# Start-up rescheduled: finer-grained input loads with separate semaphores, and the low-part remainder and first score product moved from GpSimd to VectorE

A Trainium2 kernel in raw Bass, reviewed for correctness before it was run.

## The reference

~~~python
import numpy as np
import jax
import jax.numpy as jnp
def _softmax(x, axis=-1):
    return jax.nn.softmax(x, axis=axis)
def _gelu(x):
    return jax.nn.gelu(x, approximate=True)
def _silu(x):
    return jax.nn.silu(x)
def _sigmoid(x):
    return jax.nn.sigmoid(x)
def _layernorm(x, axis=-1, eps=1e-05):
    m = jnp.mean(x, axis=axis, keepdims=True)
    v = jnp.var(x, axis=axis, keepdims=True)
    return (x - m) / jnp.sqrt(v + eps)
def _scatter_add(tgt, idx, src, axis=0):
    return tgt.at[idx].add(src)
def _segment_sum(src, seg, n):
    return jax.ops.segment_sum(src, seg, n)
kernel_name = 'mk_adj_resnorm_d2_adj_r2_8384bf'
def setup_inputs(seed: int=0):
    np.random.seed(seed)
    _w = jnp.asarray
    def _rec_inputs():
        import jax
        import jax.numpy as jnp
        _gk = jax.random.key(seed)
        x = -0.0005207 + 1.001 * jax.random.normal(jax.random.fold_in(_gk, 1), (8, 2048, 64), jnp.float32)
        _w = (1.0 + jnp.arange(2048, dtype=jnp.float32)) ** (-0.5)
        _w = _w / _w.mean()
        _pij = jnp.clip(0.00390625 * _w[:, None] * _w[None, :], 0.0, 1.0)
        _a = jax.random.uniform(jax.random.fold_in(_gk, 2), (2048, 2048)) < _pij
        adj = _a.astype(jnp.int32)
        return (x, adj)
    x, adj = _rec_inputs()
    def _L0_gnn_setup():
        import jax, jax.numpy as jnp
        import numpy as np
        B, N, FIN, FOUT = (8, 2048, 64, 64)
        NEG_SLOPE = 0.01
        key = jax.random.key(seed)
        k1, k2, k3, k4, k5 = jax.random.split(key, 5)
        inp = jax.random.normal(k1, (B, N, FIN), dtype=jnp.float32)
        adj = jax.random.randint(k2, (N, N), 0, 2, dtype=jnp.int32)
        W_w = jax.random.normal(k3, (FOUT, FIN), dtype=jnp.float32) * (1.0 / np.sqrt(FIN))
        W_b = jax.random.normal(k4, (FOUT,), dtype=jnp.float32) * 0.01
        a = jax.random.normal(k5, (2 * FOUT, N), dtype=jnp.float32) * (1.414 / np.sqrt(2 * FOUT + N))
        return {'inp': inp, 'adj': adj, 'W_w': W_w, 'W_b': W_b, 'a': a}
    _L0_gnn_all = _L0_gnn_setup()
    _L0_gnn_in = {k: v for k, v in _L0_gnn_all.items() if k in ('W_w', 'W_b', 'a')}
    del _L0_gnn_all
    def _L1_gnn_setup():
        import jax, jax.numpy as jnp
        import numpy as np
        NEG = -1e+16
        LN_EPS = 1e-05
        def _gat_layer(h, mask, b):
            scores = jnp.einsum('...nd,...md->...nm', h, h)
            scores = jnp.where(mask, scores, NEG)
            attn = jax.nn.softmax(scores, axis=-1)
            return jnp.einsum('...nm,...md->...nd', attn, h) + b
        key = jax.random.key(seed)
        ks = jax.random.split(key, 6)
        B, N, C, H, D = (8, 1024, 64, 4, 64)
        x = jax.random.normal(ks[0], (B, N, C), dtype=jnp.float32)
        graph = jax.random.randint(ks[1], (N, N), 0, 2, dtype=jnp.int32)
        bnd_h = float(np.sqrt(6.0 / (C + D)))
        Wh = jax.random.uniform(ks[2], (H, D, C), jnp.float32, -bnd_h, bnd_h)
        bh = jnp.zeros((H, D), jnp.float32)
        bnd_o = float(np.sqrt(6.0 / (H * D + D)))
        Wo = jax.random.uniform(ks[3], (D, H * D), jnp.float32, -bnd_o, bnd_o)
        bo = jnp.zeros((D,), jnp.float32)
        gamma = jnp.ones((D,), jnp.float32)
        beta = jnp.zeros((D,), jnp.float32)
        return {'x': x, 'graph': graph, 'Wh': Wh, 'bh': bh, 'Wo': Wo, 'bo': bo, 'gamma': gamma, 'beta': beta}
    _L1_gnn_all = _L1_gnn_setup()
    _L1_gnn_in = {k: v for k, v in _L1_gnn_all.items() if k in ('Wh', 'bh', 'Wo', 'bo', 'gamma', 'beta')}
    del _L1_gnn_all
    return {'x': x, 'adj': adj, 'L0_gnn_W_w': _L0_gnn_in['W_w'], 'L0_gnn_W_b': _L0_gnn_in['W_b'], 'L0_gnn_a': _L0_gnn_in['a'], 'L1_gnn_Wh': _L1_gnn_in['Wh'], 'L1_gnn_bh': _L1_gnn_in['bh'], 'L1_gnn_Wo': _L1_gnn_in['Wo'], 'L1_gnn_bo': _L1_gnn_in['bo'], 'L1_gnn_gamma': _L1_gnn_in['gamma'], 'L1_gnn_beta': _L1_gnn_in['beta']}
def reference(x, adj, L0_gnn_W_w, L0_gnn_W_b, L0_gnn_a, L1_gnn_Wh, L1_gnn_bh, L1_gnn_Wo, L1_gnn_bo, L1_gnn_gamma, L1_gnn_beta):
    import jax
    import jax.numpy as jnp
    def _L0_gnn_ref(inp, adj, W_w, W_b, a):
        import jax, jax.numpy as jnp
        import numpy as np
        B, N, FIN, FOUT = (8, 2048, 64, 64)
        NEG_SLOPE = 0.01
        h = jnp.einsum('bnf,of->bno', inp, W_w) + W_b
        h = h.at[:, 0, :].set(0.0)
        mask = (adj[1:, :] > 0).astype(h.dtype)
        neigh = jnp.einsum('ji,bjf->bif', mask, h[:, :N - 1, :])
        s = jnp.einsum('bif,fi->bi', h, a[:FOUT]) + jnp.einsum('bif,fi->bi', neigh, a[FOUT:])
        s = s.at[:, 0].set(0.0)
        hsum = h.sum(axis=1)
        h_prime = s[:, :, None] * hsum[:, None, :]
        return jnp.where(h_prime >= 0, h_prime, NEG_SLOPE * h_prime)
    def _L1_gnn_ref(x, graph, Wh, bh, Wo, bo, gamma, beta):
        import jax, jax.numpy as jnp
        import numpy as np
        NEG = -1e+16
        LN_EPS = 1e-05
        def _gat_layer(h, mask, b):
            scores = jnp.einsum('...nd,...md->...nm', h, h)
            scores = jnp.where(mask, scores, NEG)
            attn = jax.nn.softmax(scores, axis=-1)
            return jnp.einsum('...nm,...md->...nd', attn, h) + b
        B, N, C = x.shape
        H, D, _ = Wh.shape
        mask = graph + jnp.eye(N, dtype=graph.dtype) > 0
        h = jnp.einsum('bnc,hdc->bhnd', x, Wh)
        out_h = _gat_layer(h, mask[None, None], bh[None, :, None, :])
        cat = jnp.transpose(out_h, (0, 2, 1, 3)).reshape(B, N, H * D)
        z = jax.nn.leaky_relu(cat, negative_slope=0.2)
        h2 = jnp.einsum('bnk,dk->bnd', z, Wo)
        out2 = _gat_layer(h2, mask[None], bo)
        z2 = jax.nn.leaky_relu(out2, negative_slope=0.2)
        mu = jnp.mean(z2, axis=-1, keepdims=True)
        var = jnp.mean(jnp.square(z2 - mu), axis=-1, keepdims=True)
        out = (z2 - mu) * jax.lax.rsqrt(var + LN_EPS) * gamma + beta
        return out
    x = _layernorm(x + _L0_gnn_ref(x, adj, L0_gnn_W_w, L0_gnn_W_b, L0_gnn_a), axis=-1)
    x = _layernorm(x + _L1_gnn_ref(x, adj, L1_gnn_Wh, L1_gnn_bh, L1_gnn_Wo, L1_gnn_bo, L1_gnn_gamma, L1_gnn_beta), axis=-1)
    return x
_drawn_inputs = setup_inputs
def setup_inputs(seed=0):
    import zlib
    import numpy as np
    out = dict(_drawn_inputs(seed))
    spreads = {'L1_gnn_bh': (0.0, 0.1),
     'L1_gnn_bo': (0.0, 0.1),
     'L1_gnn_gamma': (1.0, 0.2),
     'L1_gnn_beta': (0.0, 0.1)}
    factors = {}
    for name, (base, spread) in spreads.items():
        noise = np.random.default_rng([zlib.crc32(name.encode()), seed]).standard_normal(out[name].shape)
        drawn = base * np.exp(spread * noise) if base else spread * noise
        out[name] = jnp.asarray(drawn.astype(out[name].dtype))
    for name, factor in factors.items():
        out[name] = (out[name] * factor).astype(out[name].dtype)
    return out
~~~

## The kernel before

This version passed the check below.

Parts that the change does not touch are left out, as marked.

~~~python
from contextlib import ExitStack, contextmanager
import concourse.bass as bass
from concourse import mybir
ALU = mybir.AluOpType
ACT = mybir.ActivationFunctionType
AX = mybir.AxisListType
F32 = mybir.dt.float32
F16 = mybir.dt.float16
BF16 = mybir.dt.bfloat16
I32 = mybir.dt.int32
U32 = mybir.dt.uint32
P = 128
B, N, D = 8, 2048, 64
H = 4
NT = N // P
BD = B * D
BANK = 512
SCALE = 32768.0
MASKED_SCORE = 1e16
EPS = 1e-5
LAYER1 = B * H
INSTANCES = LAYER1 + B
OPERAND_DMAS = 4
G = 4
UNITS = B * NT // G
FLUSH = 8
NORM_FLUSH = 9
LOG_SCALE = 10.397207708399179
HALF = NT // 2 * D
def build(nc, x, adj, w0, b0, a, wh, bh, wo, bo, gamma, beta, out):
    ctx = ExitStack()
    with ctx:
        def sb(name, shape, dt):
            return ctx.enter_context(nc.sbuf_tensor(name, shape, dt))
        def dram(name, shape, dt):
            return nc.dram_tensor(name, shape, dt, kind="Internal").ap()
        made = {}
        def sem(name):
            if name not in made:
                made[name] = ctx.enter_context(nc.semaphore(name))
# ... lines 41 to 99 left out
        ps = ctx.enter_context(nc.psum_tensor("ps", [P, 8, BANK], F32))
        block = ctx.enter_context(nc.Block())
        def pair(ap):
            return ap.rearrange("p (b c) -> p b c", c=D)
        def unrolled(eng, step, first, count, pause=None, whole=False):
            second = first == LAYER1
            def run(i, p, fresh=False):
# ... lines 107 to 130 left out
        def strided(eng, first, end, by):
            with eng.Fori(first // by, end // by) as i:
                yield i * by
        def col(ap, i, w=1):
            return ap[:, i * w:(i + 1) * w] if isinstance(i, int) else ap[:, bass.ts(i, w)]
        def gate(eng, name):
# ... lines 137 to 176 left out
        def centred(i):
            return a_work[i % 2][:, 2, :] if i // 2 % 2 == 0 else work2[:, i % 2, :]
        def adj_tile(k):
            return (k + 1) % NT
        def adjacent(t, i):
            return mask[:, t * N + i * P:t * N + (i + 1) * P]
        def high_bank(half):
            return ps[:, 4 + half, :].bitcast(BF16)
# ... lines 185 to 198 left out
        def over_features(ap):
            return ap.rearrange("p (t o) -> p t o", o=1).to_broadcast([P, NT, D])
        def parameter(k):
            return rows[:, k:k + 1, :].to_broadcast([P, NT, D])
        def x1_of(b):
            return col(xs, b, NT * D)
        def y_of(b):
            return (hi_lo[:, 0].bitcast(F32), lo_hi[:, 0].bitcast(F32), v_parts[:, 0].bitcast(F32), operands[:, 2, 1].bitcast(F32),
                    hi_lo[:, 1].bitcast(F32), lo_hi[:, 1].bitcast(F32), outs[:, 0], outs[:, 1])[b]
        def sum_of(b):
            return ps[:, 2 * b:2 * b + 2, :].rearrange("p a n -> p (a n)") if b < 4 else x1_of(b)
        def ln_of(k, b):
            return ln[:, k, b * NT:(b + 1) * NT]
        def squares(b):
            return scores[:, 0, b % 2 * NT * D:(b % 2 + 1) * NT * D]
        def group_at(back, lag, second):
            if back(lag) and back(lag)[2] % 4 == 3:
                old, held, tt = back(lag)
                return old, held, tt // 4, (old - (LAYER1 if second else 0)) * 4 + tt // 4 + 1
            return None
        def group_bank(k):
            return ps[:, 6 + k % 2, 0:4 * D]
        def group_out(held, k):
            return outs[:, held, k * 4 * D:(k + 1) * 4 * D]
        def group_squares(k):
            return operands[:, 2, 0, k % 2 * 8 * D:(k % 2 + 1) * 8 * D].bitcast(F32)
        def over_four(ap):
            return ap.rearrange("p (t o) -> p t o", o=1).to_broadcast([P, 4, D])
        def once(eng, made, n):
            eng.wait_ge(sem(f"n_{made}"), n)
        @block.sync
        def _(sp):
            sp.dma_start(w_nat[0:D, 0:D], w0).then_inc(sem("weights_loaded"), 16)
            sp.dma_start(w_nat[:, D:3 * D].rearrange("p (k c) -> p k c", k=2),
                         wh.rearrange("(k h) d c -> (h d) k c", k=2)).then_inc(sem("weights_loaded"), 16)
            sp.dma_start(w_nat[0:D, 3 * D:7 * D], wo).then_inc(sem("weights_loaded"), 16)
            sp.dma_start(bh_rows[:, :, :].rearrange("p h d -> p (h d)"),
                         bh.rearrange("h d -> (h d)").rearrange("(o n) -> o n", o=1).to_broadcast([P, H * D])).then_inc(sem("weights_loaded"), 16)
            sp.dma_start(a_in, a).then_inc(sem("weights_loaded"), 16)
            sp.wait_ge(sem("twice_cleared"), 1)
            for k in range(2):
                sp.dma_start(w0_twice[k * D:(k + 1) * D, k * D:(k + 1) * D], w0).then_inc(sem("weights_loaded"), 16)
                sp.dma_start(w0_twice[k * D:(k + 1) * D, P + k:P + k + 1], b0.rearrange("(c o) -> c o", o=1)).then_inc(sem("weights_loaded"), 16)
            for k, row in enumerate((b0, bo, gamma, beta)):
                sp.dma_start(rows[:, k, :], row.rearrange("(o c) -> o c", o=1).to_broadcast([P, D])).then_inc(sem("weights_loaded"), 16)
            def load_x(half):
                for b in range(B):
                    w = slice(half * NT // 2 * D, (half + 1) * NT // 2 * D)
                    sp.dma_start(x1_of(b)[:, w], x[b].rearrange("(p t) c -> p (t c)", t=NT)[:, w]).then_inc(sem(f"x_loaded{half}"), 16)
            def load_adj(k):
                t = adj_tile(k)
                sp.dma_start(adj_slots[k % 3], adj.rearrange("(p t) m -> p (t m)", t=NT)[:, t * N:(t + 1) * N]).then_inc(sem(f"adj_loaded{k % 3}"), 16)
            load_x(0)
            for k in range(3):
                load_adj(k)
            load_x(1)
            for k in range(3, NT):
                sp.wait_ge(sem("mask_made"), k - 2)
                load_adj(k)
                if k == 12:
                    sp.wait_ge(sem("lo_made"), NT)
                    sp.wait_ge(sem("shift_cleared"), 1)
                    sp.wait_ge(sem("hi_made"), NT)
                    for lo, hi in ((0, 112), (112, 127)):
                        sp.dma_start(shifted[lo + 1:hi + 1, 0:BD], h_hi[lo:hi, (NT - 1) * BD:NT * BD]).then_inc(sem("shifted_in"), 16)
                        sp.dma_start(shifted[lo + 1:hi + 1, BD:2 * BD], h_lo[lo:hi, (NT - 1) * BD:NT * BD]).then_inc(sem("shifted_in"), 16)
            def store_h(b, w):
                sp.wait_ge(sem("p1_lo"), b * 4 + w + 1)
                sp.dma_start(h_d[:, b * H:(b + 1) * H, w * G * P:(w + 1) * G * P] if isinstance(b, int) else
                             h_d[:, bass.ts(b, H), w * G * P:(w + 1) * G * P],
                             h_parts(w).rearrange("p (h n) -> p h n", h=H)).then_inc(sem(f"h_stored{w}"), 16)
            def store_hT(b, w):
                sp.wait_ge(sem("p1_hT_a"), b * 4 + w + 1)
                sp.wait_ge(sem("p1_hT_b"), b * 4 + w + 1)
                sp.dma_start((hT_d[b * H * P:(b + 1) * H * P, w * G * P:(w + 1) * G * P] if isinstance(b, int) else
# ... lines 274 to 281 left out
            def load_part(i, parity, k):
                s = sem(f"operands{parity}")
                if k == 3:
                    sp.dma_start(v_parts[:, parity, :], h_d[:, i, :] if isinstance(i, int) else h_d[:, bass.ds(i, 1), :]).then_inc(s, 16)
                    return
                to, row, at, rows_ = ((hi_lo, 0, 0, P), (lo_hi, 0, D, D), (lo_hi, D, 0, D))[k]
                at = i * P + at
                sp.dma_start(to[row:row + rows_, parity, :],
                             hT_d[at:at + rows_, :] if isinstance(i, int) else hT_d[bass.ds(at, rows_), :]).then_inc(s, 16)
            for w in range(4):
# ... lines 292 to 390 left out
            for b in (0, 1, 2, 3, 4, 5, 7, 6):
                once(sp, f"done{b}", 1)
                sp.dma_start(out[b].rearrange("(p t) c -> p (t c)", t=NT), x1_of(b)).then_inc(sem("out_stored"), 16)
            sp.wait_ge(sem("out_stored"), 16 * B)
        @block.gpsimd
        def _(pool):
            pool.memset(w0_twice, 0.0).then_inc(sem("twice_cleared"), 1)
            pool.memset(ident[:, :], 0.0).then_inc(sem("pool_const"), 1)
            pool.memset(node_on[:, :], 1.0).then_inc(sem("pool_const"), 1)
            pool.memset(half_neg[:, :], -0.5).then_inc(sem("pool_const"), 1)
            pool.memset(w0T2[:, :], 0.0).then_inc(sem("w0T2_cleared"), 1)
            pool.memset(shifted[0:1, :], 0.0).then_inc(sem("shift_cleared"), 1)
            pool.wait_ge(sem("pool_const"), 3)
            pool.affine_select(out=ident[:, :], in_=ident[:, :], compare_op=ALU.not_equal, fill=1.0,
                               base=0, pattern=[[-1, P]], channel_multiplier=1).then_inc(sem("pool_const"), 1)
            pool.memset(node_on[0:1, 0:1], 0.0).then_inc(sem("pool_const"), 1)
            pool.wait_ge(sem("pool_const"), 5)
            pool.tensor_copy(ident16[:, :], ident[:, :]).then_inc(sem("pool_const"), 1)
            pool.tensor_copy(ident_h[:, :], ident[:, :]).then_inc(sem("pool_const"), 1)
            pool.tensor_scalar(off_diagonal[:, :], ident[:, :], -1.0, 1.0, ALU.mult, ALU.add).then_inc(sem("off_made"), 1)
            pool.tensor_copy(node_h[:, :], node_on[:, 0:2]).then_inc(sem("node_made"), 1)
            for k in range(NT):
                pool.wait_ge(sem(f"x_loaded{k // 8}"), 16 * B)
                pool.wait_ge(sem("hi_made"), k + 1)
                remainder = pool.tensor_tensor(pair(col(h_lo, k, BD)), x_btc[:, :, k, :], pair(col(h_hi, k, BD)), ALU.subtract)
                if k == 0:
                    remainder.then_inc(sem("first_lo"), 1)
                    pool.wait_ge(sem("first_lo"), 1)
                    pool.memset(h_lo[0:1, 0:BD], 0.0).then_inc(sem("lo_made"), 1)
                else:
                    remainder.then_inc(sem("lo_made"), 1)
            pool.wait_ge(sem("a_copied"), 4)
            for k in range(NT):
                since(pool, sem("s1_made"), k - 1)
                pool.tensor_tensor(pair(work[:, k % 2, :]), x_btc[:, :, k, :], aT[:, k:k + 1, 0:D].to_broadcast([P, B, D]),
                                   ALU.mult).then_inc(sem("s1_prod"), 1)
            for i in range(NT):
                w = slice(i % 2 * B, (i % 2 + 1) * B)
                pool.wait_ge(sem("a_var"), i + 1)
                since(pool, sem("x1_done"), i - 1)
                pool.tensor_tensor(small[:, 3, w], small[:, 2, w], half_neg[:, 0:B], ALU.pow).then_inc(sem("a_rstd"), 1)
            pool.wait_ge(sem("x1_done"), NT)
            def part_step(k, u):
                since(pool, sem("p1_xT"), k - 1)
                gate(pool, "pool")
                x1 = col(xs, k, G * D).rearrange("p (s c) -> p s c", s=G)
                pool.tensor_copy(x_parts(u)[:, :, 0, :], x1).then_inc(sem("x1_hi"), 1)
                pool.wait_ge(sem("x1_hi"), k + 1)
                gate(pool, "pool")
                pool.tensor_tensor(x_parts(u)[:, :, 1, :], x1, x_parts(u)[:, :, 0, :], ALU.subtract).then_inc(sem("x1_lo"), 1)
            pool.tensor_copy(bias.rearrange("p (b h) d -> p b (h d)", h=H),
                             bh_rows[:, :, :].rearrange("p (o h) d -> p o (h d)", o=1).to_broadcast([P, B, H * D])).then_inc(sem("bias_made"), 1)
            def mask_step(t):
                m = col(mask, t, N)
                pool.tensor_scalar(m, m, -1.0, MASKED_SCORE, ALU.add, ALU.mult).then_inc(sem("mask_scaled"), 1)
                pool.wait_ge(sem("mask_scaled"), t + 1)
                gate(pool, "pool")
                d = mask[:, t * (N + P):t * (N + P) + P]
                pool.tensor_tensor(d, d, off_diagonal[:, :], ALU.mult).then_inc(sem("mask_ready"), 1)
            for t in range(NT):
                part_step(2 * t, 0)
                part_step(2 * t + 1, 1)
                mask_step(t)
            def tile_step(g, i, t, p, back, second):
                u = 1 - t % 2
                if back(1):
                    pool.wait_ge(sem("exp_done"), g)
                    gate(pool, "pool")
                    for half in range(2):
                        if back(3):
                            pool.wait_ge(sem(f"low_turned{half}{u}"), turns(g - 3, u))
                            gate(pool, "pool")
                        w = slice(half * N // 2, (half + 1) * N // 2)
                        pool.tensor_tensor(low[:, u, w], probs[:, u, w], high[:, u, w], ALU.subtract).then_inc(sem(f"low{half}"), 1)
            unrolled(pool, tile_step, 0, LAYER1)
            with pool.Fori(0, B) as b:
                pool.tensor_tensor(by_tile(x1_of(b)), by_tile(x1_of(b)), parameter(3), ALU.add).then_inc(sem("beta_added"), 1)
            unrolled(pool, tile_step, LAYER1, B)
            def scale_y(b):
                if b < 6:
                    pool.wait_ge(sem(f"y_loaded{b}"), 16)
                once(pool, "root", 1 if b < 7 else 2)
                pool.tensor_tensor(by_tile(y_of(b)), by_tile(y_of(b)), over_features(ln_of(2, b)), ALU.mult).then_inc(sem("n_scaled"), 1)
            for b in range(B):
                scale_y(b)
        @block.tensor
        def _(pe):
            pe.wait_ge(sem("pool_const"), 7)
            for _ in range(123):
                pe.transpose(banks16(7, 1)[:, 0:P], ident_h[:, :], ident_h[:, :])
            pe.wait_ge(sem("weights_loaded"), 16 * 13)
            pe.transpose(ps[0:D, 0, 0:D], w_nat[0:D, 0:D], ident[0:D, 0:D])
            for k in range(2):
                pe.transpose(ps[0:D, 0, D + k * P:D + (k + 1) * P], w_nat[:, D + k * D:D + (k + 1) * D], ident[:, :])
            for k in range(H):
                last = pe.transpose(ps[0:D, 1, k * D:(k + 1) * D], w_nat[0:D, 3 * D + k * D:3 * D + (k + 1) * D], ident[0:D, 0:D])
            last.then_inc(sem("weights_turned"), 1)
            for t in range(NT):
                a_t = a_in.rearrange("f (p t) -> f t p", t=NT)[:, t, :]
                pe.matmul(ps[:, 2 + t // 4, t % 4 * P:(t % 4 + 1) * P], a_t, w0_twice[:, 0:P], start=True, stop=True)
                turned = pe.matmul(ps[:, 6, 2 * t:2 * t + 2], a_t, w0_twice[:, P:P + 2], start=True, stop=True)
            turned.then_inc(sem("a_turned"), 1)
            pe.wait_ge(sem("weights_copied"), 2)
            pe.wait_ge(sem("w16_lo"), 4)
            pe.wait_ge(sem("a_copied"), 4)
            pe.wait_ge(sem("c_copied"), 1)
            pe.wait_ge(sem("degree_cleared"), 1)
            pe.wait_ge(sem("node_made"), 1)
            def neighbours(bank, t, i, hi, lo, start, stop):
                pe.matmul(ps[:, bank, :], adjacent(t, i), hi, start=start, stop=False)
                return pe.matmul(ps[:, bank, :], adjacent(t, i), lo, start=False, stop=stop)
            def degree(t):
                for i in range(NT):
                    pe.matmul(ps[:, 7, i:i + 1], adjacent(t, i), node_h[:, 0:1] if t < 2 else node_h[:, 1:2],
                              start=(t == adj_tile(0) and i == 0), stop=False)
            def sum_x(k):
                for g in range(4):
                    for part in (h_hi, h_lo):
                        last = pe.matmul(ps[:, 7, NT + g:NT + g + 1], part[:, k * BD + g * P:k * BD + (g + 1) * P], node_h[:, 1:2],
                                         start=False, stop=(k == NT - 1 and g == 3 and part is h_lo))
                return last
            for k in range(NT - 1):
                pe.wait_ge(sem("mask_made"), k + 1)
                pe.wait_ge(sem("hi_made"), k + 1)
                pe.wait_ge(sem("lo_made"), k + 1)
                for i in range(7):
                    neighbours(i, adj_tile(k), i, col(h_hi, k, BD), col(h_lo, k, BD), k == 0, False)
                degree(adj_tile(k))
                sum_x(k)
            pe.wait_ge(sem("mask_made"), NT)
            pe.wait_ge(sem("hi_made"), NT)
            pe.wait_ge(sem("lo_made"), NT)
            degree(0)
            sum_x(NT - 1).then_inc(sem("degree_ready"), 1)
            pe.wait_ge(sem("shifted_in"), 16 * 4)
            for i in range(4):
                last = neighbours(i, 0, i, shifted[:, 0:BD], shifted[:, BD:2 * BD], False, True)
            last.then_inc(sem("neigh_ready"), 1)
            pe.wait_ge(sem("share_product"), 1)
            pe.wait_ge(sem("x_sums_made"), 1)
            for g in range(4):
                last = pe.matmul(ps[:, 7, g * P:(g + 1) * P], x_sums[:, g, :], w0T2[:, :], start=True, stop=True)
            last.then_inc(sem("hsum_ready"), 1)
            for i in range(4, 7):
                last = neighbours(i, 0, i, shifted[:, 0:BD], shifted[:, BD:2 * BD], False, True)
            last.then_inc(sem("neigh_ready"), 1)
            for i in range(7, NT):
# ... lines 538 to 541 left out
                for k in range(NT - 1):
                    neighbours(i % 8, adj_tile(k), i, col(h_hi, k, BD), col(h_lo, k, BD), k == 0, False)
                neighbours(i % 8, 0, i, shifted[:, 0:BD], shifted[:, BD:2 * BD], False, True).then_inc(sem("neigh_ready"), 1)
            def turn_x1(k, u):
                since(pe, sem("x1_lo"), k + 1)
# ... lines 547 to 577 left out
            def tile_step(g, i, t, p, back, second):
# ... lines 579 to 591 left out
                for half in range(2):
# ... lines 593 to 599 left out
                    if turning:
# ... lines 601 to 603 left out
                        for j in range(8):
                            key = (8 * half + j) * P
                            flipped = pe.transpose(high_bank(half)[:, j * P:(j + 1) * P], high[:, u, key:key + P], ident16[:, :])
                        flipped.then_inc(sem(f"turned{half}"), 1)
                if back(3):
                    old, held, tt = back(3)
# ... lines 610 to 617 left out
                    added.then_inc(sem("high_weighed"), 1)
            unrolled(pe, tile_step, 0, LAYER1, whole=True)
            def turn_z(k, w):
                u = w % 2
# ... lines 622 to 639 left out
                pe.wait_ge(sem("p2_zT_b"), k + 1)
                since(pe, sem("p2_lo"), k - 1)
                for s in range(G):
                    for h in range(H):
                        for part in range(2):
                            last = pe.matmul(ps[:, 4 + u, s * D:(s + 1) * D], zT_parts(u)[:, (h * G + s) * P:(h * G + s + 1) * P],
                                             w16[:, 1, part, h * D:(h + 1) * D],
                                             start=(h == 0 and part == 0), stop=(h == H - 1 and part == 1))
                last.then_inc(sem("p2_h"), 1)
                if within(k - 1):
                    turn_h2(k - 1, (w + 3) % 4)
            turn_z(0, 0)
            quads(pe, p2_step)
            turn_h2(UNITS - 1, 3)
            unrolled(pe, tile_step, LAYER1, B, whole=True)
        @block.scalar
        def _(act):
            act.wait_ge(sem("pool_const"), 7)
            def high_x(half):
                act.wait_ge(sem(f"x_loaded{half}"), 16 * B)
                for k in range(half * 8, half * 8 + 8):
                    act.activation(pair(col(h_hi, k, BD)), x_btc[:, :, k, :], ACT.Copy, scale=node_on[:, k:k + 1]).then_inc(sem("hi_made"), 1)
            act.wait_ge(sem("a_turned"), 1)
            for q in range(4):
                act.copy(aT[:, 4 * q:4 * q + 4, :], ps[:, 2 + q, :].rearrange("p (j n) -> p j n", j=4)).then_inc(sem("a_copied"), 1)
            act.copy(c12[:, :, :], ps[:, 6, 0:2 * NT].rearrange("p (t k) -> p t k", k=2)).then_inc(sem("c_copied"), 1)
            high_x(0)
            high_x(1)
            def normalize(i):
                sm = small[:, :, i % 2 * B:(i % 2 + 1) * B]
                act.wait_ge(sem("a_rstd"), i + 1)
                for b in range(B):
                    scaled = act.activation(x_btc[:, b, i, :], pair(centred(i))[:, b, :], ACT.Copy, scale=sm[:, 3, b:b + 1])
                scaled.then_inc(sem("x1_done"), 1)
            for i in range(NT):
                if i % 2 == 0 and i:
                    normalize(i - 2)
                    normalize(i - 1)
                act.wait_ge(sem("a_centred"), i + 1)
                since(act, sem("a_ssq"), i - 1)
                act.square(a_work[i % 2][:, 3, :], centred(i)).then_inc(sem("a_squared"), 1)
            normalize(NT - 2)
            normalize(NT - 1)
            def copy_xT(k, u):
                act.wait_ge(sem("p1_xT"), k + 1)
                since(act, sem("p1_h"), k - 1)
# ... lines 686 to 763 left out
            def scale_x(b):
                once(act, "root2", b // 4 + 1)
                for t in range(NT):
                    w = slice(t * D, (t + 1) * D)
                    scaled = act.activation(x1_of(b)[:, w], sum_of(b)[:, w], ACT.Copy, scale=ln_of(5, b)[:, t:t + 1])
                scaled.then_inc(sem(f"n_done{b}"), 1)
            for b in range(5):
                square_x(b)
            scale_x(0)
            square_x(5)
            scale_x(1)
            square_x(6)
            scale_x(2)
            square_x(7)
            scale_x(3)
            scale_x(6)
        @block.vector
        def _(dve):
            dve.wait_ge(sem("weights_loaded"), 16 * 13)
            dve.wait_ge(sem("weights_turned"), 1)
            dve.memset(ps[:, 7, 0:NT + 4], 0.0).then_inc(sem("degree_cleared"), 1)
            dve.wait_ge(sem("w0T2_cleared"), 1)
            for k in range(2):
                dve.tensor_copy(w0T2[k * D:(k + 1) * D, k * D:(k + 1) * D], ps[0:D, 0, 0:D]).then_inc(sem("weights_copied"), 1)
            for k, wT in enumerate((ps[0:D, 0, D:D + H * D], ps[0:D, 1, 0:H * D])):
                for half in range(2):
                    w = slice(half * D, (half + 1) * D)
                    dve.tensor_copy(w16[w, k, 0, :], wT).then_inc(sem("w16_hi"), 1)
                dve.wait_ge(sem("w16_hi"), 2 * k + 2)
                for half in range(2):
                    w = slice(half * D, (half + 1) * D)
                    dve.tensor_tensor(w16[w, k, 1, :], wT, w16[0:D, k, 0, :], ALU.subtract).then_inc(sem("w16_lo"), 1)
            b0_all = rows[:, 0:1, :].to_broadcast([P, B, D])
            for k in range(NT):
                dve.wait_ge(sem(f"adj_loaded{k % 3}"), k // 3 * 16 + 16)
                dve.tensor_scalar(col(mask, adj_tile(k), N).rearrange("p (t q) -> p t q", t=NT),
                                  adj_slots[k % 3].rearrange("p (q t) -> p t q", t=NT), 0.0, None, ALU.is_gt).then_inc(sem("mask_made"), 1)
                if k >= 8:
                    for j in (2 * k - 16, 2 * k - 15):
                        dve.wait_ge(sem("s1_prod"), j + 1)
                        dve.tensor_reduce(s1[:, j, :], pair(work[:, j % 2, :]), AX.X, ALU.add).then_inc(sem("s1_made"), 1)
            dve.wait_ge(sem("degree_ready"), 1)
            dve.wait_ge(sem("c_copied"), 1)
            dve.tensor_copy(x_sums, ps[:, 7, NT:NT + 4].rearrange("p (g o) -> p g o", o=1).to_broadcast([P, 4, P])).then_inc(sem("x_sums_made"), 1)
            dve.tensor_tensor(shares[:, :], ps[:, 7, 0:NT], c12[:, :, 1], ALU.mult).then_inc(sem("share_product"), 1)
            dve.wait_ge(sem("share_product"), 1)
            dve.tensor_tensor(shares[:, :], shares[:, :], c12[:, :, 0], ALU.add).then_inc(sem("shares_made"), 1)
            dve.wait_ge(sem("shares_made"), 1)
            dve.wait_ge(sem("s1_made"), NT)
            dve.tensor_tensor(s1[:, :, :], s1[:, :, :], shares[:, :].rearrange("p (t o) -> p t o", o=1).to_broadcast([P, NT, B]),
                              ALU.add).then_inc(sem("s1_made"), 1)
            def over(ap):
                return ap.rearrange("p (b o) -> p b o", o=1).to_broadcast([P, B, D])
            def spread(i):
                v, sm = i % 2, small[:, :, i % 2 * B:(i % 2 + 1) * B]
                dve.wait_ge(sem("a_squared"), i + 1)
                dve.tensor_reduce(sm[:, 2, :], pair(a_work[v][:, 3, :]), AX.X, ALU.add).then_inc(sem("a_ssq"), 1)
            def variance(i):
                sm = small[:, :, i % 2 * B:(i % 2 + 1) * B]
                dve.wait_ge(sem("a_ssq"), i + 1)
                dve.tensor_scalar(sm[:, 2, :], sm[:, 2, :], 1.0 / D, EPS, ALU.mult, ALU.add).then_inc(sem("a_var"), 1)
            for i0 in range(0, NT, 2):
                dve.wait_ge(sem("neigh_ready"), 1 if i0 < 3 else max(2, i0 - 3))
                both = [(i, a_work[i % 2], small[:, :, i % 2 * B:(i % 2 + 1) * B]) for i in (i0, i0 + 1)]
                for i, w, sm in both:
                    dve.tensor_tensor(pair(w[:, 0, :]), pair(ps[:, i % 8, :]), aT[:, i:i + 1, D:P].to_broadcast([P, B, D]),
                                      ALU.mult).then_inc(sem("neigh_free"), 1)
                if i0 == 0:
                    dve.wait_ge(sem("hsum_ready"), 1)
                    dve.scalar_tensor_tensor(pair(hsum[:, :]), b0_all, float(N - 1), pair(ps[:, 7, :]),
                                             ALU.mult, ALU.add).then_inc(sem("hsum_copied"), 1)
                    dve.wait_ge(sem("s1_made"), NT + 1)
                    dve.wait_ge(sem("hsum_copied"), 1)
                for i, w, sm in both:
                    dve.wait_ge(sem("neigh_free"), i + 1)
                    dve.tensor_reduce(sm[:, 0, :], pair(w[:, 0, :]), AX.X, ALU.add).then_inc(sem("s2_made"), 1)
                for i, w, sm in both:
                    dve.wait_ge(sem("s2_made"), i + 1)
                    dve.tensor_tensor(sm[:, 1, :], sm[:, 0, :], s1[:, i, :], ALU.add).then_inc(sem("s_sum"), 1)
                for i, w, sm in both:
                    dve.wait_ge(sem("s_sum"), i + 1)
                    dve.tensor_scalar(sm[:, 1, :], sm[:, 1, :], node_on[:, i:i + 1], None, ALU.mult).then_inc(sem("s_made"), 1)
                for i, w, sm in both:
                    dve.wait_ge(sem("s_made"), i + 1)
                    dve.tensor_tensor(pair(w[:, 0, :]), pair(hsum[:, :]), over(sm[:, 1, :]), ALU.mult).then_inc(sem("hp"), 1)
                if i0:
                    for i in (i0 - 2, i0 - 1):
# ... lines 851 to 853 left out
                for i, w, sm in both:
                    dve.wait_ge(sem("hp"), i + 1)
                    dve.scalar_tensor_tensor(w[:, 1, :], w[:, 0, :], 0.01, w[:, 0, :], ALU.mult, ALU.max).then_inc(sem("hp_leaky"), 1)
                for i, w, sm in both:
                    dve.wait_ge(sem("hp_leaky"), i + 1)
                    dve.tensor_tensor(pair(w[:, 1, :]), pair(w[:, 1, :]), x_btc[:, :, i, :], ALU.add).then_inc(sem("a_y"), 1)
                for i, w, sm in both:
                    dve.wait_ge(sem("a_y"), i + 1)
                    dve.tensor_reduce(sm[:, 0, :], pair(w[:, 1, :]), AX.X, ALU.add).then_inc(sem("a_mean"), 1)
                for i, w, sm in both:
                    dve.wait_ge(sem("a_mean"), i + 1)
                    since(dve, sem("x1_done"), i - 3)
                    dve.scalar_tensor_tensor(pair(centred(i)), over(sm[:, 0, :]), -1.0 / D, pair(w[:, 1, :]),
                                             ALU.mult, ALU.add).then_inc(sem("a_centred"), 1)
            for i in (NT - 2, NT - 1):
                spread(i)
# ... lines 870 to 875 left out
            def p1_step(k, w, b):
                u = w % 2
                dve.wait_ge(sem("p1_hi"), k + 1)
                dve.tensor_tensor(by_tiles(h_parts(w), 1), products(u), by_tiles(h_parts(w), 0), ALU.subtract).then_inc(sem("p1_lo"), 1)
                if within(k - 1):
                    copy_hT(k - 1, (w + 3) % 4)
            quads(dve, p1_step)
            copy_hT(UNITS - 1, 3)
            def tile_step(g, i, t, p, back, second):
# ... lines 885 to 898 left out
                if t < NT:
                    dve.wait_ge(sem("masked1"), g + 1)
                    dve.tensor_scalar(shifted_max[:, u:u + 1], neg_max[:, u:u + 1], LOG_SCALE, None, ALU.add).then_inc(sem("max_shifted"), 1)
                if back(2):
                    if isinstance(i, int) and i == 0 and t <= 3:
# ... lines 904 to 932 left out
            def split_z(back, second):
# ... lines 934 to 937 left out
                if group_at(back, 7, second):
                    old, held, k, n = group_at(back, 7, second)
                    dve.wait_ge(sem("out_high"), n)
                    dve.tensor_tensor(z_halves(held, k, 1), by_tile(group_bank(k)), z_halves(held, k, 0), ALU.subtract).then_inc(sem("out_copied"), 1)
            def normalize(back, second):
                if group_at(back, 5, second):
# ... lines 944 to 946 left out
                if group_at(back, 6, second):
                    old, held, k, n = group_at(back, 6, second)
                    total = ln[:, 0, k % 2 * 4:k % 2 * 4 + 4]
                    dve.wait_ge(sem("n_leaky"), n)
                    dve.tensor_reduce(total, by_tile(group_bank(k)), AX.X, ALU.add).then_inc(sem("n_sum"), 1)
                    dve.wait_ge(sem("n_sum"), n)
                    dve.scalar_tensor_tensor(by_tile(group_bank(k)), over_four(total), -1.0 / D, by_tile(group_bank(k)), ALU.mult, ALU.add).then_inc(sem("n_centred"), 1)
                if group_at(back, 7, second):
                    old, held, k, n = group_at(back, 7, second)
                    dve.wait_ge(sem("n_squared"), n)
                    dve.tensor_tensor(by_tile(group_out(held, k)), by_tile(group_bank(k)),
                                      rows[:, 2:3, :].to_broadcast([P, 4, D]), ALU.mult).then_inc(sem("out_copied"), 1)
                if group_at(back, 9, second):
                    old, held, k, n = group_at(back, 9, second)
# ... lines 961 to 963 left out
                    dve.tensor_reduce(ln[:, 1, first:first + 4] if isinstance(old, int) else ln[:, 1, bass.ds(first, 4)],
                                      by_tile(group_squares(k)), AX.X, ALU.add).then_inc(sem("n_ssq"), 1)
            dve.wait_ge(sem("mask_ready"), NT)
            dve.wait_ge(sem("bias_made"), 1)
# ... lines 968 to 977 left out
            def p2_step(k, w, b):
# ... lines 979 to 982 left out
                dve.tensor_tensor(h2_part(w, 1), ps[:, 4 + u, 0:G * D].rearrange("p (s d) -> p s d", s=G), h2_part(w, 0),
                                  ALU.subtract).then_inc(sem("p2_lo"), 1)
                if within(k - 1):
                    copy_h2T(k - 1, (w + 3) % 4)
# ... lines 987 to 989 left out
            def centre_x(b):
                x2 = sum_of(b)
                once(dve, "scaled", b + 1)
                dve.wait_ge(sem("beta_added"), B)
                dve.tensor_tensor(x2, y_of(b), x1_of(b), ALU.add).then_inc(sem("n_added"), 1)
                once(dve, "added", b + 1)
                dve.tensor_reduce(ln_of(3, b), by_tile(x2), AX.X, ALU.add).then_inc(sem("n_sum2"), 1)
                once(dve, "sum2", b + 1)
                dve.scalar_tensor_tensor(by_tile(x2), over_features(ln_of(3, b)), -1.0 / D, by_tile(x2), ALU.mult, ALU.add).then_inc(sem("n_centred2"), 1)
            def spread_x(b):
                once(dve, "squared2", b + 1)
                dve.tensor_reduce(ln_of(4, b), by_tile(squares(b)), AX.X, ALU.add).then_inc(sem("n_ssq2"), 1)
            newton_steps = []
            def roots(k, first, end, total, n, name):
# ... lines 1004 to 1021 left out
            def scale_x(b):
                once(dve, "root2", 2)
                dve.tensor_tensor(by_tile(x1_of(b)), by_tile(x1_of(b)), over_features(ln_of(5, b)), ALU.mult).then_inc(sem(f"n_done{b}"), 1)
            unrolled(dve, tile_step, LAYER1, B, pause=lambda: roots(1, 0, B - 1, "ssq", 4 * (B - 1), "root"))
            centre_x(0)
# ... lines 1027 to 1038 left out
_INS = ['x', 'adj', 'L0_gnn_W_w', 'L0_gnn_W_b', 'L0_gnn_a', 'L1_gnn_Wh', 'L1_gnn_bh', 'L1_gnn_Wo', 'L1_gnn_bo',
        'L1_gnn_gamma', 'L1_gnn_beta']
def kernel(**inputs):
# ... lines 1042 to 1047 left out
    for name in _INS:
        v = _np.ascontiguousarray(inputs[name])
        arrays[f"in_{name}"] = v
        args.append(nc.dram_tensor(f"in_{name}", v.shape, _mybir.dt.from_np(v.dtype), kind="ExternalInput").ap())
    args.append(nc.dram_tensor("out_0", (B, N, D), F32, kind="ExternalOutput").ap())
# ... lines 1053 to 1056 left out
~~~

## The change

The change shortens the start of the kernel by letting each engine begin on the first data it needs instead of waiting for all thirteen parameter loads. `x` arrives in four strided DMAs of four node tiles each, interleaved with the first adjacency tiles, and the parameters are split over `w0_loaded`, `a_loaded`, `weights_loaded` and `rows_loaded`. TensorE turns `a` before the layer-1 weights, and ScalarE makes the first four high parts while that runs. VectorE takes over the low parts, with the node-0 zero folded in through `node_on`, and the `x * aT` products, all interleaved with the mask tiles.

~~~diff
--- before.py
+++ after.py
@@ -227,32 +227,35 @@
         def once(eng, made, n):
             eng.wait_ge(sem(f"n_{made}"), n)
         @block.sync
         def _(sp):
-            sp.dma_start(w_nat[0:D, 0:D], w0).then_inc(sem("weights_loaded"), 16)
-            sp.dma_start(w_nat[:, D:3 * D].rearrange("p (k c) -> p k c", k=2),
-                         wh.rearrange("(k h) d c -> (h d) k c", k=2)).then_inc(sem("weights_loaded"), 16)
-            sp.dma_start(w_nat[0:D, 3 * D:7 * D], wo).then_inc(sem("weights_loaded"), 16)
-            sp.dma_start(bh_rows[:, :, :].rearrange("p h d -> p (h d)"),
-                         bh.rearrange("h d -> (h d)").rearrange("(o n) -> o n", o=1).to_broadcast([P, H * D])).then_inc(sem("weights_loaded"), 16)
-            sp.dma_start(a_in, a).then_inc(sem("weights_loaded"), 16)
+            sp.dma_start(w_nat[0:D, 0:D], w0).then_inc(sem("w0_loaded"), 16)
             sp.wait_ge(sem("twice_cleared"), 1)
             for k in range(2):
-                sp.dma_start(w0_twice[k * D:(k + 1) * D, k * D:(k + 1) * D], w0).then_inc(sem("weights_loaded"), 16)
-                sp.dma_start(w0_twice[k * D:(k + 1) * D, P + k:P + k + 1], b0.rearrange("(c o) -> c o", o=1)).then_inc(sem("weights_loaded"), 16)
-            for k, row in enumerate((b0, bo, gamma, beta)):
-                sp.dma_start(rows[:, k, :], row.rearrange("(o c) -> o c", o=1).to_broadcast([P, D])).then_inc(sem("weights_loaded"), 16)
-            def load_x(half):
-                for b in range(B):
-                    w = slice(half * NT // 2 * D, (half + 1) * NT // 2 * D)
-                    sp.dma_start(x1_of(b)[:, w], x[b].rearrange("(p t) c -> p (t c)", t=NT)[:, w]).then_inc(sem(f"x_loaded{half}"), 16)
+                sp.dma_start(w0_twice[k * D:(k + 1) * D, k * D:(k + 1) * D], w0).then_inc(sem("w0_loaded"), 16)
+                sp.dma_start(w0_twice[k * D:(k + 1) * D, P + k:P + k + 1], b0.rearrange("(c o) -> c o", o=1)).then_inc(sem("w0_loaded"), 16)
+            sp.dma_start(a_in, a).then_inc(sem("a_loaded"), 16)
+            def load_x(q):
+                w = slice(q * G * D, (q + 1) * G * D)
+                sp.dma_start(xs[:, :].rearrange("p (b n) -> p b n", b=B)[:, :, w],
+                             x.rearrange("b (p t) c -> p b (t c)", t=NT)[:, :, w]).then_inc(sem(f"x_loaded{q}"), 16)
             def load_adj(k):
                 t = adj_tile(k)
                 sp.dma_start(adj_slots[k % 3], adj.rearrange("(p t) m -> p (t m)", t=NT)[:, t * N:(t + 1) * N]).then_inc(sem(f"adj_loaded{k % 3}"), 16)
             load_x(0)
-            for k in range(3):
-                load_adj(k)
+            load_adj(0)
+            sp.dma_start(w_nat[:, D:3 * D].rearrange("p (k c) -> p k c", k=2),
+                         wh.rearrange("(k h) d c -> (h d) k c", k=2)).then_inc(sem("weights_loaded"), 16)
+            sp.dma_start(w_nat[0:D, 3 * D:7 * D], wo).then_inc(sem("weights_loaded"), 16)
             load_x(1)
+            load_adj(1)
+            sp.dma_start(bh_rows[:, :, :].rearrange("p h d -> p (h d)"),
+                         bh.rearrange("h d -> (h d)").rearrange("(o n) -> o n", o=1).to_broadcast([P, H * D])).then_inc(sem("rows_loaded"), 16)
+            for k, row in enumerate((b0, bo, gamma, beta)):
+                sp.dma_start(rows[:, k, :], row.rearrange("(o c) -> o c", o=1).to_broadcast([P, D])).then_inc(sem("rows_loaded"), 16)
+            load_x(2)
+            load_adj(2)
+            load_x(3)
             for k in range(3, NT):
                 sp.wait_ge(sem("mask_made"), k - 2)
                 load_adj(k)
                 if k == 12:
@@ -408,23 +411,8 @@
             pool.tensor_copy(ident16[:, :], ident[:, :]).then_inc(sem("pool_const"), 1)
             pool.tensor_copy(ident_h[:, :], ident[:, :]).then_inc(sem("pool_const"), 1)
             pool.tensor_scalar(off_diagonal[:, :], ident[:, :], -1.0, 1.0, ALU.mult, ALU.add).then_inc(sem("off_made"), 1)
             pool.tensor_copy(node_h[:, :], node_on[:, 0:2]).then_inc(sem("node_made"), 1)
-            for k in range(NT):
-                pool.wait_ge(sem(f"x_loaded{k // 8}"), 16 * B)
-                pool.wait_ge(sem("hi_made"), k + 1)
-                remainder = pool.tensor_tensor(pair(col(h_lo, k, BD)), x_btc[:, :, k, :], pair(col(h_hi, k, BD)), ALU.subtract)
-                if k == 0:
-                    remainder.then_inc(sem("first_lo"), 1)
-                    pool.wait_ge(sem("first_lo"), 1)
-                    pool.memset(h_lo[0:1, 0:BD], 0.0).then_inc(sem("lo_made"), 1)
-                else:
-                    remainder.then_inc(sem("lo_made"), 1)
-            pool.wait_ge(sem("a_copied"), 4)
-            for k in range(NT):
-                since(pool, sem("s1_made"), k - 1)
-                pool.tensor_tensor(pair(work[:, k % 2, :]), x_btc[:, :, k, :], aT[:, k:k + 1, 0:D].to_broadcast([P, B, D]),
-                                   ALU.mult).then_inc(sem("s1_prod"), 1)
             for i in range(NT):
                 w = slice(i % 2 * B, (i % 2 + 1) * B)
                 pool.wait_ge(sem("a_var"), i + 1)
                 since(pool, sem("x1_done"), i - 1)
@@ -477,20 +465,22 @@
         def _(pe):
             pe.wait_ge(sem("pool_const"), 7)
             for _ in range(123):
                 pe.transpose(banks16(7, 1)[:, 0:P], ident_h[:, :], ident_h[:, :])
-            pe.wait_ge(sem("weights_loaded"), 16 * 13)
+            pe.wait_ge(sem("w0_loaded"), 16 * 5)
             pe.transpose(ps[0:D, 0, 0:D], w_nat[0:D, 0:D], ident[0:D, 0:D])
+            pe.wait_ge(sem("a_loaded"), 16)
+            for t in range(NT):
+                a_t = a_in.rearrange("f (p t) -> f t p", t=NT)[:, t, :]
+                pe.matmul(ps[:, 2 + t // 4, t % 4 * P:(t % 4 + 1) * P], a_t, w0_twice[:, 0:P], start=True, stop=True)
+                turned = pe.matmul(ps[:, 6, 2 * t:2 * t + 2], a_t, w0_twice[:, P:P + 2], start=True, stop=True)
+            turned.then_inc(sem("a_turned"), 1)
+            pe.wait_ge(sem("weights_loaded"), 16 * 2)
             for k in range(2):
                 pe.transpose(ps[0:D, 0, D + k * P:D + (k + 1) * P], w_nat[:, D + k * D:D + (k + 1) * D], ident[:, :])
             for k in range(H):
                 last = pe.transpose(ps[0:D, 1, k * D:(k + 1) * D], w_nat[0:D, 3 * D + k * D:3 * D + (k + 1) * D], ident[0:D, 0:D])
             last.then_inc(sem("weights_turned"), 1)
-            for t in range(NT):
-                a_t = a_in.rearrange("f (p t) -> f t p", t=NT)[:, t, :]
-                pe.matmul(ps[:, 2 + t // 4, t % 4 * P:(t % 4 + 1) * P], a_t, w0_twice[:, 0:P], start=True, stop=True)
-                turned = pe.matmul(ps[:, 6, 2 * t:2 * t + 2], a_t, w0_twice[:, P:P + 2], start=True, stop=True)
-            turned.then_inc(sem("a_turned"), 1)
             pe.wait_ge(sem("weights_copied"), 2)
             pe.wait_ge(sem("w16_lo"), 4)
             pe.wait_ge(sem("a_copied"), 4)
             pe.wait_ge(sem("c_copied"), 1)
@@ -654,18 +644,19 @@
             unrolled(pe, tile_step, LAYER1, B, whole=True)
         @block.scalar
         def _(act):
             act.wait_ge(sem("pool_const"), 7)
-            def high_x(half):
-                act.wait_ge(sem(f"x_loaded{half}"), 16 * B)
-                for k in range(half * 8, half * 8 + 8):
+            def high_x(q):
+                act.wait_ge(sem(f"x_loaded{q}"), 16)
+                for k in range(4 * q, 4 * q + 4):
                     act.activation(pair(col(h_hi, k, BD)), x_btc[:, :, k, :], ACT.Copy, scale=node_on[:, k:k + 1]).then_inc(sem("hi_made"), 1)
+            high_x(0)
             act.wait_ge(sem("a_turned"), 1)
             for q in range(4):
                 act.copy(aT[:, 4 * q:4 * q + 4, :], ps[:, 2 + q, :].rearrange("p (j n) -> p j n", j=4)).then_inc(sem("a_copied"), 1)
             act.copy(c12[:, :, :], ps[:, 6, 0:2 * NT].rearrange("p (t k) -> p t k", k=2)).then_inc(sem("c_copied"), 1)
-            high_x(0)
-            high_x(1)
+            for q in range(1, 4):
+                high_x(q)
             def normalize(i):
                 sm = small[:, :, i % 2 * B:(i % 2 + 1) * B]
                 act.wait_ge(sem("a_rstd"), i + 1)
                 for b in range(B):
@@ -778,9 +769,20 @@
             scale_x(3)
             scale_x(6)
         @block.vector
         def _(dve):
-            dve.wait_ge(sem("weights_loaded"), 16 * 13)
+            def low_x(k):
+                dve.wait_ge(sem(f"x_loaded{k // 4}"), 16)
+                dve.wait_ge(sem("hi_made"), k + 1)
+                dve.scalar_tensor_tensor(pair(col(h_lo, k, BD)), x_btc[:, :, k, :], node_on[:, k:k + 1], pair(col(h_hi, k, BD)),
+                                         ALU.mult, ALU.subtract).then_inc(sem("lo_made"), 1)
+            def make_mask(k):
+                dve.wait_ge(sem(f"adj_loaded{k % 3}"), k // 3 * 16 + 16)
+                dve.tensor_scalar(col(mask, adj_tile(k), N).rearrange("p (t q) -> p t q", t=NT),
+                                  adj_slots[k % 3].rearrange("p (q t) -> p t q", t=NT), 0.0, None, ALU.is_gt).then_inc(sem("mask_made"), 1)
+            dve.wait_ge(sem("pool_const"), 7)
+            low_x(0)
+            make_mask(0)
             dve.wait_ge(sem("weights_turned"), 1)
             dve.memset(ps[:, 7, 0:NT + 4], 0.0).then_inc(sem("degree_cleared"), 1)
             dve.wait_ge(sem("w0T2_cleared"), 1)
             for k in range(2):
@@ -793,16 +795,20 @@
                 for half in range(2):
                     w = slice(half * D, (half + 1) * D)
                     dve.tensor_tensor(w16[w, k, 1, :], wT, w16[0:D, k, 0, :], ALU.subtract).then_inc(sem("w16_lo"), 1)
             b0_all = rows[:, 0:1, :].to_broadcast([P, B, D])
+            dve.wait_ge(sem("a_copied"), 4)
             for k in range(NT):
-                dve.wait_ge(sem(f"adj_loaded{k % 3}"), k // 3 * 16 + 16)
-                dve.tensor_scalar(col(mask, adj_tile(k), N).rearrange("p (t q) -> p t q", t=NT),
-                                  adj_slots[k % 3].rearrange("p (q t) -> p t q", t=NT), 0.0, None, ALU.is_gt).then_inc(sem("mask_made"), 1)
-                if k >= 8:
-                    for j in (2 * k - 16, 2 * k - 15):
-                        dve.wait_ge(sem("s1_prod"), j + 1)
-                        dve.tensor_reduce(s1[:, j, :], pair(work[:, j % 2, :]), AX.X, ALU.add).then_inc(sem("s1_made"), 1)
+                if k:
+                    for j in (2 * k - 1, 2 * k):
+                        if j < NT:
+                            low_x(j)
+                    make_mask(k)
+                v = work[:, k % 2, :]
+                dve.tensor_tensor(pair(v), x_btc[:, :, k, :], aT[:, k:k + 1, 0:D].to_broadcast([P, B, D]), ALU.mult).then_inc(sem("s1_prod"), 1)
+                dve.wait_ge(sem("s1_prod"), k + 1)
+                dve.tensor_reduce(s1[:, k, :], pair(v), AX.X, ALU.add).then_inc(sem("s1_made"), 1)
+            dve.wait_ge(sem("rows_loaded"), 16 * 5)
             dve.wait_ge(sem("degree_ready"), 1)
             dve.wait_ge(sem("c_copied"), 1)
             dve.tensor_copy(x_sums, ps[:, 7, NT:NT + 4].rearrange("p (g o) -> p g o", o=1).to_broadcast([P, 4, P])).then_inc(sem("x_sums_made"), 1)
             dve.tensor_tensor(shares[:, :], ps[:, 7, 0:NT], c12[:, :, 1], ALU.mult).then_inc(sem("share_product"), 1)
~~~

## The check

The check is the build for the chip, then a run in the instruction-level simulator with its race detector on. The run must end, and the outputs must be finite and agree with the reference within bounds. The ways it can end:

A. it passes
B. a data race: two accesses to the same memory (SBUF, PSUM or DRAM) that nothing orders, a PSUM bank conflict among them
C. a semaphore race: a wait that different increments can meet, or an increment or clear that is not ordered with a wait and can change what the wait sees
D. deadlock or hang: instructions wait on each other for ever, whether the build finds the cycle, the simulator stops, or the run times out
E. NaN or inf turns up in an output or on the way
F. wrong values: finite, but they differ from the reference by more than the check allows
G. a read of memory that was never written or still holds another tile's data, or an access out of bounds
H. the build refuses the kernel: no space, an operand or instruction that the hardware rules do not allow, or a check of the builder such as low-precision accumulation
I. the chip stops the program with an error

## The review, before the run

**Load semaphores.**
- `w0_loaded` gets one DMA plus 2×2, so 5×16 = 80. TensorE waits for `16 * 5`.
- `a_loaded` gets 16 and the wait is 16. `weights_loaded` now gets two DMAs (`wh`, `wo`) and the wait is `16 * 2`.
- `rows_loaded` gets `bh_rows` plus four rows, 80, and the wait is `16 * 5`. Each `x_loaded{q}` has one DMA and a wait of 16.
- Every wait asks for the full total, so no partial set of increments can meet it.
- No remaining visible wait asks for 13 `weights_loaded`.

**x layout.** `load_x(q)` writes columns `q*256..` of each 1024-wide batch block. That is tiles 4q to 4q+3, matching `k // 4` in `low_x` and `range(4 * q, 4 * q + 4)` in `high_x`. The source `p b (t c)` has the same p, t, c order as before. Both sides are [128, 8, 256], the partition is dim 0, and runs are 1 KiB.

**Low parts.** Loop trip k makes tiles 2k-1 and 2k, so the order is 0, then 1,2, up to 13,14, then 15 at k=8. `lo_made` reaches 16 in tile order, so TensorE's `lo_made >= k + 1` means tile k. Node 0 gives x·0 − 0 = 0, because `h_hi` was scaled by the same `node_on`; the dropped memset is not missed. `node_on` is final at `pool_const` 7, which VectorE now waits for.

**First score product.** `x_btc` tile k has been waited for, because `low_x` runs at or ahead of k. `aT` is covered by `a_copied` 4. The reduce waits for `s1_prod` k+1. `work[:, k % 2]` is rewritten two trips later on the same engine, with a wait on the next product between. `s1_made` still counts 16, then 17.

**Deadlock.** SP issues `load_x(3)` and three adjacency tiles before its first `mask_made` wait. At k=12 SP stops for `lo_made` 16, which VectorE reaches at its trip 8 using adjacency tiles up to 8; up to 12 are already issued. Slot reuse waits for `mask_made` k-2, the mask that read that slot. VectorE's early wait for `hi_made` 1 needs only `x_loaded0` and `pool_const`. `high_x(0)` stands before the `a_turned` wait, so there is no cycle through TensorE.

**PSUM.** `a` goes to banks 2 to 6, the weights to banks 0 and 1. ScalarE reads 2 to 6 while TensorE writes 0 and 1. VectorE reads 0 and 1 after `weights_turned`, and its memset of bank 7 follows the warm-up transposes by the same semaphore. TensorE overwrites these banks only after `weights_copied`, `w16_lo`, `a_copied`, `c_copied` and `degree_cleared`. The late transposes into bank 0 clear bits, not the earlier data, as the Trainium skill's page "PSUM — Partial Sum Buffer" states.

**Orderings GpSimd used to carry.** GpSimd reads `bh_rows` and `rows` only after `x1_done`. That follows `a_centred`, which follows VectorE's `rows_loaded` wait. The same chain puts the last low part, product and neighbour matmul (`neigh_ready` 11) before GpSimd reuses any memory. SP still waits for `shift_cleared` itself.

**Operands.** `scalar_tensor_tensor` mixes fp32 `x` with the narrow `h_hi`. All inputs are in SBUF, start at partition 0 and have two free dims. Values equal the old subtraction.

**Least trust.** The allocations are not shown. `h_hi` tiles 0 to 3 and `h_lo` tile 0 may now be written before `a_turned`; previously both came after it. If either shared bytes with `a_in`, `w0_twice` or `w_nat`, that would be a race. A rough budget of the adjacency phase suggests no need for it: mask 64 KiB, `xs` 32, high and low 32, slots 24, `a_in` 8, `aT` 8, work areas about 24, near 192 KiB of 208. `work` cannot share with the slots or `shifted`, since the old GpSimd products already ran unordered against those loads. A smaller doubt is interleaved strided reads of `xs` beside strided loads in flight. Their bytes are disjoint, and the old halves already ran that way.

The change adds four more semaphores net by a count of the visible names.

A 0.86, B 0.06, C 0.01, D 0.02, E 0.01, F 0.01, G 0.01, H 0.02, I 0.00.
Forecast: A.

## The result

The version passed the check.

## An earlier try

An earlier version of this change failed with a semaphore race:

~~~text
SemaphoreRace: PE (I-4742) waits for semaphore $105 weights_loaded >= 32, which can be met by SP (I-61) (incremented it to 16), SP (I-62) (incremented it to 32) and also by SP (I-68) (incremented it to 96), SP (I-69) (incremented it to 112): on hardware the wait may pass after either.
~~~

From that version to this one:

~~~diff
--- before.py
+++ after.py
@@ -243,21 +243,21 @@
                 sp.dma_start(adj_slots[k % 3], adj.rearrange("(p t) m -> p (t m)", t=NT)[:, t * N:(t + 1) * N]).then_inc(sem(f"adj_loaded{k % 3}"), 16)
             load_x(0)
             load_adj(0)
             sp.dma_start(w_nat[:, D:3 * D].rearrange("p (k c) -> p k c", k=2),
                          wh.rearrange("(k h) d c -> (h d) k c", k=2)).then_inc(sem("weights_loaded"), 16)
             sp.dma_start(w_nat[0:D, 3 * D:7 * D], wo).then_inc(sem("weights_loaded"), 16)
             load_x(1)
             load_adj(1)
             sp.dma_start(bh_rows[:, :, :].rearrange("p h d -> p (h d)"),
-                         bh.rearrange("h d -> (h d)").rearrange("(o n) -> o n", o=1).to_broadcast([P, H * D])).then_inc(sem("weights_loaded"), 16)
+                         bh.rearrange("h d -> (h d)").rearrange("(o n) -> o n", o=1).to_broadcast([P, H * D])).then_inc(sem("rows_loaded"), 16)
             for k, row in enumerate((b0, bo, gamma, beta)):
-                sp.dma_start(rows[:, k, :], row.rearrange("(o c) -> o c", o=1).to_broadcast([P, D])).then_inc(sem("weights_loaded"), 16)
+                sp.dma_start(rows[:, k, :], row.rearrange("(o c) -> o c", o=1).to_broadcast([P, D])).then_inc(sem("rows_loaded"), 16)
             load_x(2)
             load_adj(2)
             load_x(3)
             for k in range(3, NT):
                 sp.wait_ge(sem("mask_made"), k - 2)
                 load_adj(k)
                 if k == 12:
                     sp.wait_ge(sem("lo_made"), NT)
                     sp.wait_ge(sem("shift_cleared"), 1)
@@ -793,25 +793,27 @@
                     dve.tensor_copy(w16[w, k, 0, :], wT).then_inc(sem("w16_hi"), 1)
                 dve.wait_ge(sem("w16_hi"), 2 * k + 2)
                 for half in range(2):
                     w = slice(half * D, (half + 1) * D)
                     dve.tensor_tensor(w16[w, k, 1, :], wT, w16[0:D, k, 0, :], ALU.subtract).then_inc(sem("w16_lo"), 1)
             b0_all = rows[:, 0:1, :].to_broadcast([P, B, D])
             dve.wait_ge(sem("a_copied"), 4)
             for k in range(NT):
                 if k:
-                    low_x(k)
+                    for j in (2 * k - 1, 2 * k):
+                        if j < NT:
+                            low_x(j)
                     make_mask(k)
                 v = work[:, k % 2, :]
                 dve.tensor_tensor(pair(v), x_btc[:, :, k, :], aT[:, k:k + 1, 0:D].to_broadcast([P, B, D]), ALU.mult).then_inc(sem("s1_prod"), 1)
                 dve.wait_ge(sem("s1_prod"), k + 1)
                 dve.tensor_reduce(s1[:, k, :], pair(v), AX.X, ALU.add).then_inc(sem("s1_made"), 1)
-            dve.wait_ge(sem("weights_loaded"), 16 * 7)
+            dve.wait_ge(sem("rows_loaded"), 16 * 5)
             dve.wait_ge(sem("degree_ready"), 1)
             dve.wait_ge(sem("c_copied"), 1)
             dve.tensor_copy(x_sums, ps[:, 7, NT:NT + 4].rearrange("p (g o) -> p g o", o=1).to_broadcast([P, 4, P])).then_inc(sem("x_sums_made"), 1)
             dve.tensor_tensor(shares[:, :], ps[:, 7, 0:NT], c12[:, :, 1], ALU.mult).then_inc(sem("share_product"), 1)
             dve.wait_ge(sem("share_product"), 1)
             dve.tensor_tensor(shares[:, :], shares[:, :], c12[:, :, 0], ALU.add).then_inc(sem("shares_made"), 1)
             dve.wait_ge(sem("shares_made"), 1)
             dve.wait_ge(sem("s1_made"), NT)
             dve.tensor_tensor(s1[:, :, :], s1[:, :, :], shares[:, :].rearrange("p (t o) -> p t o", o=1).to_broadcast([P, NT, B]),
~~~

## Which parts matter

Each of these was run through the same check:

- the change without its part at lines 231 to 247 (from `sp.dma_start(w_nat[0:D, 0:D], w0).then_inc(sem("weights_loaded"), 16)`) of the kernel before: was refused by the build ("IndexError: slice (Some(1024), Some(1536), None) for dimension 1 is out of range [0, 1024] for [128, 1024] /   line 1066, in kernel: build(nc, *args) /   line 229, in build: @block.sync")
- the change without its part at lines 782 to 804 (from `dve.wait_ge(sem("weights_loaded"), 16 * 13)`) of the kernel before: deadlocked ("DeadlockException: Deadlock detected! / simulate(): machine quiescent with 19 timeline(s) still parked — deadlock: /   core 0 I-17705: parked on SemWait { wait: SyncWait { sync_type: semaphore, id: 219, ant_name: Some("a_centred"), wait_mode: sem_ge_imm, wait_value: Some(1), wait_reg: None }, receive_overhead_ns: 8 }")

## Why

**Semaphore totals.** This is where the earlier try failed. Its `weights_loaded` carried seven DMAs: `wh`, `wo`, `bh_rows` and four rows, up to 112. TensorE waited for 32, and VectorE for `16 * 7`. The tool reports that 32 "can be met by" the first two DMAs "and also by" later ones, so TensorE could have turned layer-1 weights that had not landed.

The passing version moves the five row loads to `rows_loaded`. Now `weights_loaded` totals 32 against `16 * 2`, `rows_loaded` 80 against `16 * 5`, `w0_loaded` 80 against `16 * 5`, and `a_loaded` and each `x_loaded{q}` 16 against 16. No visible wait asks for part of a set in flight. The reused `adj_loaded{k % 3}` is safe because `sp.wait_ge(sem("mask_made"), k - 2)` lets tile k start only after the mask from tile k-3 is made.

**The stop at k == 12.** SP issues tile 12, then waits for `lo_made` 16, and only afterwards issues tile 13. VectorE makes low part 0 first, two in each of trips 1 to 7, and tile 15 in trip 8: 1 + 14 + 1 = 16. That needs masks only up to 7.

In the earlier try each trip ran `low_x(k)` and then `make_mask(k)`. By trip 13 `lo_made` would be 14, and `make_mask(13)` would wait for tile 13, which SP issues only after `lo_made` reaches 16. By this count that version would also have deadlocked. The semaphore race was reported instead, so this is not run.

**The move from GpSimd to VectorE.** The run without the VectorE part deadlocked. There, VectorE begins with its old wait for `weights_loaded` at `16 * 13` = 208, while only 32 can arrive. That wait precedes every `a_centred` increment in VectorE's order. ScalarE's visible wait `act.wait_ge(sem("a_centred"), i + 1)`, after its `high_x` calls, matches the parked wait for value 1. The tool names one of 19 timelines, so VectorE's place follows from the counts. Past that wait, the low parts and products would still have no producer.

**Loads.** Keeping the old first part failed at build. The old `load_x(half)` with `load_x(2)` gives slice 1024 to 1536 of a 1024-wide block. This shows that the definition and its calls must change together; it tests no ordering.

**Node 0.** `node_on` is final at the fifth `pool_const` increment and VectorE waits for 7. `h_hi` is scaled by the same column, so the low part is x·0 − 0. Leaving out the scalar would have put node 0's whole `x` in `h_lo`, since the later memset is gone (not run).

**Late readers of the rows.** VectorE waits for `rows_loaded` before it uses `b0_all`. GpSimd copies `bh_rows` only after `x1_done` reaches NT, which follows `a_centred` and so that wait.

**Not settled.** The allocations are left out. The pass shows no reported race for `h_hi` written before `a_turned`, but not where the buffers lie. No time is shown.

## On a chip

No chip run is shown, so the start-up time saved is open. By the Trainium skill's page "DMA: Bandwidth & Descriptors", DMAs share 16 engines that finish independently; the full-total waits in the code allow any order of arrival, but how much the finer loads overlap with compute would have to be measured.

## The review in hindsight

The forecast was right. The deciding step was the line "Every wait asks for the full total, so no partial set of increments can meet it", reached by counting DMAs per semaphore. That is exactly the property the earlier try lacked, with seven DMAs behind a wait for 32. The second good step was to work out SP's stop at k=12 with numbers.

One small slip and one reason that was not needed did not change the result. The deadlock paragraph says VectorE reaches `lo_made` 16 "using adjacency tiles up to 8". In trip 8 the low part comes before `make_mask(8)`, so masks up to 7 suffice.

It also says "`high_x(0)` stands before the `a_turned` wait, so there is no cycle through TensorE". That holds, but a cycle is ruled out without it: TensorE increments `a_turned` after waits on GpSimd and DMAs only, before any wait on VectorE. An `a_turned` wait ahead of `high_x(0)` would therefore delay it without closing a cycle (not run).

The doubt about shared bytes was fairly placed, as the allocations are left out, and the run reported no race there.

## What to carry to other kernels

When one load semaphore is split so that engines can start earlier, count the DMAs on each new semaphore and check that every wait asks for all that can be in flight, unless the rest are issued only behind a wait for the counted ones; a wait for the first two of seven issued without such a wait is a race even though they are issued first. When work moves to another engine, move its waits and its producers together. The run with the old VectorE part deadlocked, by the counts at its old `weights_loaded` total of 208, before the missing producers could matter. If a loop that consumes loads also produces what the loader waits for, count which trip meets that wait and which loads the trip needs.
